# A change to a kernel

A Trainium2 kernel in raw Bass. Each change is traced through the code before it is run; then its result is given, and at the end why.

## The inputs

The reference program's inputs, by name, type and shape:

~~~text
x: float32 [3125, 256]
src: int32 [50000]
dst: int32 [50000]
edge_attr_2: float32 [50000, 2]
L0_gnn_W_forward: float32 [64, 256]
L0_gnn_W_reverse: float32 [64, 256]
L0_gnn_attn_forward: float32 [1, 4, 64]
L0_mix_Wq: float32 [4, 256, 256]
L0_mix_Wk: float32 [4, 256, 256]
L0_mix_Wv: float32 [4, 256, 256]
L0_mix_Wo: float32 [4, 256, 256]
L0_mix_bo: float32 [4, 256]
L0_mix_ln1_g: float32 [4, 256]
L0_mix_ln1_b: float32 [4, 256]
L0_mix_W1: float32 [4, 256, 1024]
L0_mix_b1: float32 [4, 1024]
L0_mix_W2: float32 [4, 1024, 256]
L0_mix_b2: float32 [4, 256]
L0_mix_ln2_g: float32 [4, 256]
L0_mix_ln2_b: float32 [4, 256]
L0_ffn_gate_w: float32 [256, 8]
L0_ffn_gate_b: float32 [8]
L0_ffn_W1: float32 [8, 256, 512]
L0_ffn_b1: float32 [8, 512]
L0_ffn_W2: float32 [8, 512, 256]
L0_ffn_b2: float32 [8, 256]
L1_gnn_weight: float32 [512, 256]
L1_gnn_bias: float32 [256]
L1_mix_w_qkv: float32 [256, 768]
L1_mix_b_qkv: float32 [768]
L1_mix_kln_g: float32 [32]
L1_mix_kln_b: float32 [32]
L1_mix_vln_g: float32 [32]
L1_mix_vln_b: float32 [32]
L1_mix_w1: float32 [256, 256]
L1_mix_b1: float32 [256]
L1_mix_w2: float32 [256, 256]
L1_mix_b2: float32 [256]
L1_ffn_Wr: float32 [256, 8]
L1_ffn_br: float32 [8]
L1_ffn_W1: float32 [8, 256, 256]
L1_ffn_b1: float32 [8, 256]
L1_ffn_g1: float32 [8, 256]
L1_ffn_be1: float32 [8, 256]
L1_ffn_m1: float32 [8, 256]
L1_ffn_v1: float32 [8, 256]
L1_ffn_W2: float32 [8, 256, 256]
L1_ffn_b2: float32 [8, 256]
L1_ffn_g2: float32 [8, 256]
L1_ffn_be2: float32 [8, 256]
L1_ffn_m2: float32 [8, 256]
L1_ffn_v2: float32 [8, 256]
L1_ffn_Wo: float32 [8, 256, 256]
L1_ffn_bo: float32 [8, 256]
~~~

## The kernel

This version passes the check below. Parts that the changes do not touch are left out, as marked.

~~~python
from contextlib import ExitStack, contextmanager
import concourse.bass as bass
from concourse import mybir
F32 = mybir.dt.float32
R32 = mybir.dt.float32r
I32 = mybir.dt.int32
ALU = mybir.AluOpType
ACT = mybir.ActivationFunctionType
AX = mybir.AxisListType
P = 128
D = 256
H = D // P
N = 3125
TP = 125
NT = N // TP
GT = 5
NG = NT // GT
TS = TP + 1
E = 50000
CH = 128
NCH = 400
RW = 100
RR = NCH // RW
CG = 10
NCG = NCH // CG
GC = CG // 2
PR = CG // 2
NPR = NCH // 2
W = 48
WS = 128
NW = 25
NP = NW * WS
MH = 4
MF = 64
TW = 2 * MF + 2 * MH
# ... lines 36 to 52 left out
def loop(engine, count, *tallies):
    start = [(t.base, t.n) for t, _ in tallies]
    with engine.Fori(0, count) as i:
        for (t, per), (b, n) in zip(tallies, start):
            t.base, t.n = i * per + (b + n), 0
        yield i
        for t, per in tallies:
            assert t.n == per, (t.n, per)
    for (t, per), (b, n) in zip(tallies, start):
        t.base, t.n = b, n + count * per
NL = 4
AH = 8
AD = D // AH
FF = 4 * D
FT = FF // P
NE = 8
MT = 4
SUB = ((0, 3), (3, 2))
A_SCALE = float(AD) ** -0.25
MW = MF + MH
KW = D + 1
# ... lines 74 to 79 stand in the diff
UB = 2
NU = NCH // UC
T_MOE = NT
TURN_LAG = 8
ACT_GO = 2 + MH
T_L1 = T_MOE + NT
T_FFN1 = T_L1 + NT
F_LAYER = 2 * FT * NG
F_MOE = NL * F_LAYER
NUN = 32
UT = 2 * P
F_RET = F_MOE + NUN * MT
F_FFN1 = F_RET + NG * 2 * 4
Y_MOE = NT
Y_EXP = Y_MOE + NT
Q_MOE = NG
Q_ROWS = Q_MOE
Q_L1 = Q_ROWS + NG
Q_FFN1 = Q_L1
# ... lines 99 to 119 left out
def build(nc, ctx, a, out):
    def sem(name):
        return ctx.enter_context(nc.semaphore(name))
    def sb(name, shape, dt=F32, scope=ctx):
        return scope.enter_context(nc.sbuf_tensor(name, shape, dt))
# ... lines 125 to 130 left out
    spill = dram("spill", (NCG, P, CG * MW))
# ... lines 132 to 136 left out
    z = sb("z", [TP, NT, D])
    srcT = sb("srcT", [P, NCH + 2 * CG], I32)
    relT = sb("relT", [P, NCH + UC])
    restT = sb("restT", [P, NCH])
    base_i = sb("base_i", [1, NPR], I32)
    posT = sb("posT", [P, NCH])
    slot_i = sb("slot_i", [1, RW], I32)
    side = sb("side", [TP, 2, RW])
    rest_i = sb("rest_i", [1, 1], I32)
    dinv = sb("dinv", [TP, NT])
    lng = sb("lng", [P, NL, 2, H])
    lnb = sb("lnb", [P, NL, 2, H])
    b1c = sb("b1c", [P, NL, FT])
    b1s = sb("b1s", [P, NL, FT])
    st6 = sb("st6", [TP, GT, 6])
    mv = sb("mv", [TP, GT, 2])
    ve = sb("ve", [TP, GT])
    sd = sb("sd", [TP, GT])
    rstd = sb("rstd", [TP, GT])
    m12 = sb("m12", [TP, 2, NT])
    si = sb("si", [P, 2 * NT], I32)
    r7 = sb("r7", [TP, 3, NT])
    hn = sb("hn", [TP, GT, D])
    s0 = ExitStack()
    bns = sb("bns", [P, NE, 4, H], F32, s0)
    bne = sb("bne", [P, 2, 4, H], F32, s0)
    s0a = ExitStack()
    bnraw = sb("bnraw", [2 * 5 * NE, D], F32, s0a)
    bnp = sb("bnp", [P, 2, 5, NE * H], F32, s0a)
    bnh = sb("bnh", [P, 2, NE * H], F32, s0a)
    ohs1 = sb("ohs1", [P, WS], R32, s0a)
    iow1 = sb("iow1", [P, WS], F32, s0a)
    s0a.close()
    g1 = sb("g1", [TP, G_RING, D], F32, s0)
    g_sq = sb("g_sq", [TP, D], F32, s0)
    w_bn = sb("w_bn", [TP, NT, 6], F32, s0)
    w_mv = sb("w_mv", [TP, NT, 2], F32, s0)
    ss, ssr, w_ve, w_nm, w_rs, w_nr = [sb(k, [TP, NT], F32, s0) for k in ("ss", "ssr", "w_ve", "w_nm", "w_rs", "w_nr")]
    w_half = sb("w_half", [TP, 1], F32, s0)
    s0.close()
    hT = [sb(f"hT{k}", [P, H, GT, TS], R32) for k in range(2)]
    gf = sb("gf", [P, 2, 3 * TS])
    s0 = ExitStack()
    qT = sb("qT", [P, H, D], F32, s0)
    s0.close()
# ... lines 182 to 195 left out
    pa = ctx.enter_context(nc.psum_tensor("pa", [P, 3, 512], F32))
    pb = ctx.enter_context(nc.psum_tensor("pb", [P, 2, 512], F32))
# ... lines 198 to 203 left out
    m1 = sb("m1", [P, GC, MW], F32, sg)
    m2 = sb("m2", [P, 2, GC, MW], F32, sg)
# ... lines 206 to 223 left out
    wfr = sb("wfr", [MF, 2, D], F32, s1)
    att = sb("att", [MH, MF], F32, s1)
    attT = sb("attT", [MF, MH], F32, s1)
    wcf = sb("wcf", [P, H, TW], F32, s1)
    wcat = [sb(f"wcat{k}", [P, H, TW], R32, s1) for k in range(2)]
    s1_low = sb("s1_low", [P, 7264], F32, s1)
    trow = sb("trow", [TP, NT, TW], F32, s1)
    x_bn = sb("x_bn", [TP, NT, 6], F32, s1)
    x_mv = sb("x_mv", [TP, NT, 2], F32, s1)
    x_ve = sb("x_ve", [TP, NT], F32, s1)
    x_nm = sb("x_nm", [TP, NT], F32, s1)
    x_rs = sb("x_rs", [TP, NT], F32, s1)
    x_nr = sb("x_nr", [TP, NT], F32, s1)
    x_half = sb("x_half", [TP, GT], F32, s1)
    posf = sb("posf", [RW, RR, CH], F32, s1)
    wrapf = sb("wrapf", [RW, RR, CH], F32, s1)
    row_i = sb("row_i", [P, 1], I32, s1)
    rowf = sb("rowf", [P, 1], F32, s1)
    g_base, g_slot, g_node, g_first, g_end = [sb(k, [RW, 1], F32, s1) for k in ("g_base", "g_slot", "g_node", "g_first", "g_end")]
    g_thr = sb("g_thr", [RW, NT - 1], F32, s1)
    g_cmp = sb("g_cmp", [RW, NT - 1], F32, s1)
    g_diag = sb("g_diag", [RW, RW], F32, s1)
    s1.close()
# ... lines 247 to 253 stand in the diff
    ohs = sb("ohs", [P, WS], F32, s3)
    iow = sb("iow", [P, WS], F32, s3)
    acc = sb("acc", [MF + 1, MH + 1, NP], F32, s3)
    gout = sb("gout", [TP, 2, D], F32, s3)
    den = sb("den", [TP, 2, 2, MH], F32, s3)
    um = sb("um", [TP, TP], F32, s3)
    tri = sb("tri", [P, NE, NE], F32, s3)
    idi = sb("idi", [TP, NT], I32, s3)
    s3.close()
    s5 = ExitStack()
    qs = sb("qs", [TP, NT, D], F32, s5)
    hk = sb("hk", [TP, 2, GT, KW + 1], F32, s5)
    ks = sb("ks", [TP, 2, GT, D], F32, s5)
    rT = [sb(f"rT{k}", [P, H, GT, TS], R32, s5) for k in range(2)]
    nT = [sb(f"nT{k}", [P, H, 3, TS], R32, s5) for k in range(2)]
    s5r = ExitStack()
    wqkr = sb("wqkr", [P, H, 2 * D], F32, s5r)
    s5r.close()
    wqk = [sb(f"wqk{k}", [P, H, 2 * D], R32, s5) for k in (1, 0)][::-1]
# ... lines 273 to 275 left out
    w1 = [sb(f"w1{k}", [P, H, FF], R32, s5) for k in (1, 0)][::-1]
# ... lines 277 to 279 left out
    w2 = [sb(f"w2{k}", [P, FT, D], R32, s5) for k in (1, 0)][::-1]
    mo = [sb(f"mo{k}", [P, H, D], R32, s5) for k in range(2)]
    cs = sb("cs", [P, H, KW], F32, s5)
    cm = sb("cm", [P, H, P], F32, s5)
    bqb = sb("bqb", [TP, D], F32, s5)
    bor = sb("bor", [1, 2, D], F32, s5)
    b2r = sb("b2r", [2, 2, D], F32, s5)
    b2h = sb("b2h", [2, D], R32, s5)
    b2x = sb("b2x", [P, 2, D], R32, s5)
    minus = sb("minus", [P, TP], R32, s5)
    two_rows = sb("two_rows", [P, 1], F32, s5)
    quarter = sb("quarter", [1, P], F32, s5)
    wv = sb("wv", [P, H, D], F32, s5)
    wo = sb("wo", [P, H, D], F32, s5)
    kmx = sb("kmx", [TP, D], F32, s5)
    kmy = sb("kmy", [TP, D], F32, s5)
    kmt = sb("kmt", [P, H], F32, s5)
    kmr = sb("kmr", [P, 2, H], F32, s5)
    kmd = sb("kmd", [P, H], F32, s5)
    corr = sb("corr", [P, H], F32, s5)
    cr = sb("cr", [P, H], F32, s5)
    qm = sb("qm", [TP, GT * AH], F32, s5)
    qr = sb("qr", [TP, GT * AH], F32, s5)
    mhalf = sb("mhalf", [TP, GT], F32, s5)
    n_bn, h_bn = [sb(f"{k}_bn", [TP, GT, 6], F32, s5) for k in "nh"]
    n_mv, h_mv = [sb(f"{k}_mv", [TP, GT, 2], F32, s5) for k in "nh"]
    n_ve, h_ve = [sb(f"{k}_ve", [TP, GT], F32, s5) for k in "nh"]
    n_nm, h_nm = [sb(f"{k}_nm", [TP, GT], F32, s5) for k in "nh"]
    n_rs, h_rs = [sb(f"{k}_rs", [TP, GT], F32, s5) for k in "nh"]
    n_nr, h_nr = [sb(f"{k}_nr", [TP, GT], F32, s5) for k in "nh"]
    s5.close()
    s5.close()
    sg.close()
    s6m = ExitStack()
    e1 = sb("e1", [P, 3, H, MT * P], F32, s6m)
    e2 = sb("e2", [P, NE, MT, D], F32, s6m)
    hid = sb("hid", [P, MT, UT], F32, s6m)
    hn2 = sb("hn2", [TP, GT, D], F32, s6m)
    xtT = sb("xtT", [P, 2, H, UT], F32, s6m)
    be6 = sb("be6", [P, NE, D], F32, s6m)
    xtok = sb("xtok", [P, 4, D], F32, s6m)
    yo = sb("yo", [P, 2, D], F32, s6m)
    b1r = sb("b1r", [P, NE, MT], F32, s6m)
    b1u = sb("b1u", [P, NUN, MT], F32, s6m)
    tabi = sb("tabi", [P, 2 * NUN], I32, s6m)
    uei = sb("uei", [1, NUN], I32, s6m)
# ... lines 326 to 414 left out
    wbank = [pa[:, 0], pa[:, 1], pa[:, 2], pb[:, 0], pb[:, 1]]
# ... lines 416 to 459 left out
    def bursts(m):
        k = NGA * UG + 5 * m
        at = k + UG - m % UG
        return (range(k, at), range(at, k + 5)) if m < NMA else (range(0), range(0))
    def chunk_landed(k):
        b = k % (UB * UG)
        return s[f"rw{b}"], (32 * len(range(b, NT, 4)) if b < 4 else past.get(f"rw{b}", 0)) + 16 * (k // (UB * UG) + 1)
    def chunk_used(k):
        n, c = divmod(k, UG)
        return (s["win_ps"], NPR + n + 1) if c == UG - 1 else (s["ch_used"], past["ch_used"] + n * (UG - 1) + c + 1)
    def groups_added(n):
        return NPR + PR + 2 * n
# ... lines 472 to 484 left out
    for n in ("stage x_ld edge_ld w_ld const pool_w dve_w dve_go act_go pe_go "
              "mvr sdr hn_ready t_ps t_hi t_lo y_ps y_used row_st "
              "settle_DVE settle_PE settle_Pool settle_SP settle_Activation gat0 gat1 msg_ready msg_st0 msg_st1 "
              "msg_ld0 msg_ld1 msg_one oh_ready wm_ready ax_ready win_ps win_used "
              "g_ps g_used out_st "
              "up_ps gf_done f_hi f_lo act_used "
              "sm_ld bo_ld b2_ready wq_ld wvo_ld w1_ld w2_ld wq_hi wq_lo bq_go bq_ps bq_ev w1_hi w1_lo b1_ps b1_ready w1b w2_hi w2_lo "
              "n_st n_rs n_ap n_T n_hi n_lo h_st h_rs h_ap h_T h_hi h_lo q_sm q_T q_hi q_lo m_ps m_add "
              "kp_ps k_ev qp_ps q_ev kmax km_T km_red km_d km_go bc_ps k_sub k_corr k_exp q_sub q_exp "
              "t_acc cs_up tn_go tn_T ta_go cx_ps cx_go mo_ps mo_hi mo_lo d_ps d_add "
              "xin_ld p6_ld lg_go ex_go cw_go e_ready "
              "t1_st0 t1_st1 t1_st2 t1_st3 t1_st4 z_ready p7_ld kv_go sq_go kv_ready pe7 dve7 g7 "
              "ra_ld ra_used ra_oh ra_mm ra_w rb_ld rb_in rb_oh rb_mm rb_w rb_sum "
              "cwt cwg_in row_go rw0 rw1 rw2 rw3 rw4 rw7 o1_ready "
              "p9_ld f_ld0 f_ld1 f_split bn_go act9").split():
        s[n] = sem(n)
    past = {}
    for new, old, value in (("e_ld0", "wq_ld", 128), ("e_ld1", "bo_ld", 128), ("e_ld2", "wvo_ld", 128), ("e_ld3", "sm_ld", 320),
                            ("row2_st0", "row_st", 32 * NG + 16), ("row2_st1", "x_ld", 32), ("x_ld1", "p7_ld", 0), ("x_ld2", "p9_ld", 0),
                            ("x_ld3", "f_ld0", 0), ("x_ld4", "f_ld1", 0), ("be6_ld", "w_ld", 48),
# ... lines 505 to 511 stand in the diff
        s[new], past[new] = s[old], value
    block = ctx.enter_context(nc.Block())
    xg = a["x"].rearrange("(g t p) d -> g p t d", g=NG, p=TP)
    og = out.rearrange("(g t p) d -> g p t d", g=NG, p=TP)
    def x_loaded(g):
        return s[f"x_ld{g}"] if g else s["x_ld"]
    def by_rows(dst, src_):
        for rows in (slice(0, 112), slice(112, TP)):
            yield dst[rows], src_[rows]
    def stage_end(eng, n):
        eng.drain().then_inc(s["stage"], 1)
        eng.wait_ge(s["stage"], 5 * n)
    def settle(eng):
        eng.sem_inc(s["settle_" + eng.engine.name], 1)
    def slot_free(t, j):
        return t + (2, 0, 1, 1, 1)[j]
    def hi_lo_products(ps, lhs, rhs, first=True, last=True):
        for n, (l, r) in enumerate(((0, 0), (0, 1), (1, 0))):
            mm = nc.tensor.matmul(ps, lhs(l), rhs(r), start=first and n == 0, stop=last and n == 2)
# ... lines 531 to 538 left out
    def expert_of(values, u):
        return bass.ds(values[u], 1)
# ... lines 541 to 575 left out
    def _(sp):
# ... lines 577 to 586 left out
        def edge_rows(to, flat, first, n, at=0, size=row, k=1):
            sp.dma_start(to[first:first + n, at * k:(at + size) * k],
                         flat[(first * row + at) * k:((first + n - 1) * row + at + size) * k].rearrange("(p e) -> p e", p=n)
                         ).then_inc(s["edge_ld"], 16)
        def pad_rows(to, flat, k=1):
# ... lines 592 to 640 left out
        def up_load(l):
            sp.dma_start(w1r[:, :, :], a["L0_mix_W1"][l].rearrange("(h p) n -> p h n", p=P)).then_inc(s["w1_ld"], 16)
        def down_load(l):
            sp.dma_start(w2r[:, :, :], a["L0_mix_W2"][l].rearrange("(c p) n -> p c n", p=P)).then_inc(s["w2_ld"], 16)
        def store_message(i):
            sp.wait_ge(s["msg_ready"], i + 1)
            sp.dma_start(spill[i // 2][:, i % 2 * GC * MW:(i % 2 + 1) * GC * MW],
                         m2[:, i % 2].rearrange("p c f -> p (c f)")).then_inc(s[f"msg_st{i % 2}"], 16)
        down_load(0)
        for i in range(MSG_HEAD):
            if i + 1 < NL:
                sp.wait_ge(s["b1_ps"], i + 1)
                bias_load(NL - 2 - i)
            store_message(i)
        for k, (l, g) in enumerate(slots):
            if g == 0 and l + 1 < NL:
                sp.wait_ge(s["qp_ps"], 3 * NG * (l + 1))
                sp.wait_ge(s["kp_ps"], 3 * NG * (l + 1))
                sp.wait_ge(s["mo_ps"], l + 1)
                sp.wait_ge(s["b2_ready"], l)
                layer_loads(l + 1)
            for i in range(MSG_SLOT[g]):
                if i == 2 and g == NG - 1 and l + 1 < NL:
                    sp.wait_ge(s["up_ps"], F_LAYER * (l + 1))
                    up_load(l + 1)
                    sp.wait_ge(s["act_used"], F_LAYER * (l + 1) + 4)
                    down_load(l + 1)
                store_message(msg_first[k] + i)
# ... lines 669 to 685 stand in the diff
                sp.wait_ge(s["ra_used"], n + 1)
                sp.dma_start(msg[:, 0].rearrange("p c f -> p (c f)"),
                             spill[bass.ds(n, 1)].rearrange("o p c -> p (o c)")).then_inc(s["ra_ld"], 16)
        stage_end(sp, 3)
        for e in range(NE):
            sp.dma_start(e2[:, e, :, :],
                         a["L0_ffn_W2"][e].rearrange("(c p) n -> p c n", p=P)).then_inc(s[f"e_ld{e // 2}"], 16)
            if e == 0:
                sp.dma_start(be6[:, :, :].rearrange("p e d -> p (e d)"),
                             a["L0_ffn_b2"].rearrange("(o e) d -> o (e d)", o=1).to_broadcast([P, NE * D])).then_inc(s["be6_ld"], 16)
                sp.dma_start(b1r[:, :, :], a["L0_ffn_b1"].rearrange("e (c p) -> p e c", p=P),
                             allow_slow_non_contiguous=True).then_inc(s["be6_ld"], 16)
            if e < NG:
                sp.wait_ge(s["hn_ready"], T_MOE + (e + 1) * GT + 1)
                for to, of in by_rows(table2.rearrange("(g t p) c -> g p t c", g=NG, p=TP)[e], gate_rows(e)[:, :, :]):
                    sp.dma_start(to, of).then_inc(s[f"row2_st{e % 2}"], 16)
        def p9(out_, in_):
            sp.dma_start(out_, in_).then_inc(s["p9_ld"], 16)
        for n in range(2):
# ... lines 705 to 708 left out
        sp.wait_ge(s["tab_go"], past["tab_go"] + 1)
# ... lines 710 to 717 left out
        for u in range(NUN):
            for i in range(2):
                sp.wait_ge(s["yo_go"], past["yo_go"] + 2 * u + i + 1)
# ... lines 721 to 772 left out
    def _(pool):
# ... lines 774 to 801 left out
        def fetch(i):
# ... lines 803 to 806 left out
            for c in range(GC):
                pool.indirect_dma_start(out=gat[:, i % 2, c, :], out_offset=None, in_=table0,
                                        in_offset=bass.IndirectOffsetOnAxis(ap=srcT[:, i * GC + c:i * GC + c + 1], axis=0)
                                        ).then_inc(s[f"gat{i % 2}"], 16)
        def n_root(l, g, part):
# ... lines 812 to 814 left out
            me.link(pool, nc.gpsimd.tensor_tensor(n_rs[:, j], n_ve[:, j], mhalf[:, j], ALU.pow))
            nc.gpsimd.tensor_tensor(n_nr[:, j], n_nm[:, j], n_rs[:, j], ALU.mult).then_inc(s["n_rs"], 1)
        def h_root(l, g, part):
# ... lines 818 to 820 left out
            me.link(pool, nc.gpsimd.tensor_tensor(h_rs[:, j], h_ve[:, j], mhalf[:, j], ALU.pow))
            nc.gpsimd.tensor_tensor(h_nr[:, j], h_nm[:, j], h_rs[:, j], ALU.mult).then_inc(s["h_rs"], 1)
        me(nc.gpsimd.memset(mhalf[:, :], -0.5))
# ... lines 824 to 827 left out
        def fetch_next(i):
            if i + 2 < 2 * NCG:
# ... lines 830 to 839 left out
                fetch_next(g - 1)
        for l in range(NL):
            more = l + 1 < NL
            if l:
                n_root(l, NG - 1, 1)
            for part in range(2):
                h_root(l, 0, part)
            for g in range(NG):
                i = msg_first[group(l, g)]
                if more and g:
                    n_root(l + 1, g - 1, 1)
                fetch_next(i)
                if g + 1 < NG:
                    for part in range(2):
                        h_root(l, g + 1, part)
                fetch_next(i + 1)
                if more:
                    n_root(l + 1, g, 0)
                for n in range(2, MSG_SLOT[g]):
# ... lines 859 to 866 stand in the diff
        def weigh_hots(n):
            if n == 0:
# ... lines 869 to 874 stand in the diff
                                        ex[:, cols, 0:MH - 1].unsqueeze(3).to_broadcast([P, k, MH - 1, W]),
# ... lines 876 to 883 stand in the diff
                me(nc.gpsimd.tensor_tensor(z[:, t, :], z[:, t, :], xin[:, t, :], ALU.add))
        me(nc.gpsimd.memset(tri[:, :, :], 1.0))
        me(nc.gpsimd.memset(um[:, :], 1.0))
        me(nc.gpsimd.memset(bnh[:, :, :], -0.5))
        me(nc.gpsimd.iota(idi[:, :], pattern=[[TP, NT]], base=0, channel_multiplier=1))
        me.join(pool)
        me(nc.gpsimd.affine_select(out=tri[:, :, :], in_=tri[:, :, :], compare_op=ALU.is_ge, fill=0.0,
                                   base=-1, pattern=[[1, NE], [-1, NE]], channel_multiplier=0))
        me(nc.gpsimd.affine_select(out=um[:, :], in_=um[:, :], compare_op=ALU.is_ge, fill=0.0,
                                   base=-1, pattern=[[1, TP]], channel_multiplier=-1))
        me.join(pool)
        pool.nop().then_inc(s["const"], 1)
        stage_end(pool, 3)
        for n in range(NT + 3):
            if n < NT:
                pool.wait_ge(s["g_used"], n + 1)
                nc.gpsimd.tensor_tensor(z[:, n, :], z[:, n, :], gout[:, n % 2, :], ALU.add).then_inc(s["z_add"], 1)
            if n >= 3:
                t = n - 3
                pool.wait_ge(s["z_ve"], past["z_ve"] + 2 * (t + 1))
                me.link(pool, nc.gpsimd.tensor_tensor(rs6[:, 2, t:t + 1], rs6[:, 0, t:t + 1], mhalf[:, 0:1], ALU.pow))
                me.join(pool)
                nc.gpsimd.tensor_tensor(rs6[:, 3, t:t + 1], rs6[:, 1, t:t + 1], rs6[:, 2, t:t + 1], ALU.mult).then_inc(s["z_nr"], 1)
        for b in range(2):
            pool.wait_ge(s[f"row2_st{b}"], past[f"row2_st{b}"] + 32 * len(range(b, NG, 2)))
        pool.wait_ge(s["tab_go"], past["tab_go"] + 2)
        for u in range(NUN):
            if u >= 2:
                pool.wait_ge(s["xg_T"], past["xg_T"] + u - 1)
            for i in range(2):
                pool.indirect_dma_start(out=xtok[:, u % 2 * 2 + i, :], out_offset=None, in_=table2,
                                        in_offset=bass.IndirectOffsetOnAxis(ap=tabi[:, 2 * u + i:2 * u + i + 1], axis=0)
# ... lines 916 to 919 left out
        for i in range(2):
            pool.wait_ge(s[f"yo_st{i}"], past[f"yo_st{i}"] + 16 * NUN)
        for t in range(NT):
            if t >= 4:
                pool.wait_ge(s["cg_used"], past["cg_used"] + t - 3)
            for k in range(2):
                pool.indirect_dma_start(out=cg_rows(t, k), out_offset=None, in_=yslots,
                                        in_offset=bass.IndirectOffsetOnAxis(ap=si[:, k * NT + t:k * NT + t + 1], axis=0)
                                        ).then_inc(s[f"cg_ld{t % 4}"], 16)
        with pool.If(rest_flag(pool) == 1):
            for j in range(GT):
                pool.wait_ge(s[f"t1_st{j}"], 32 * NG)
            with pool.Fori(0, NU) as n:
                pool.wait_ge(s["rb_in"], n + 1)
                settle(pool)
                for c in range(UC):
                    pool.indirect_dma_start(out=x_rows[:, 0, c, :].bitcast(F32), out_offset=None, in_=table1,
                                            in_offset=bass.IndirectOffsetOnAxis(ap=idx1[:, c:c + 1], axis=0)
                                            ).then_inc(s["rb_ld"], 16)
            pool.wait_ge(s["rb_sum"], 1)
        def fetch_groups(groups):
            for k in range(groups.start * UG, groups.stop * UG):
# ... lines 942 to 944 left out
                at = edge_group(n) * UG + c
                pool.indirect_dma_start(out=x_rows[:, n % UB, c, :].bitcast(F32), out_offset=None, in_=table1,
                                        in_offset=bass.IndirectOffsetOnAxis(ap=srcT[:, at:at + 1], axis=0)
# ... lines 948 to 977 left out
    def _(pe):
# ... lines 979 to 999 left out
        for w in range(2):
            for h in range(H):
                nc.tensor.transpose(pb[:, 0, (w * H + h) * MF:(w * H + h + 1) * MF],
                                    wfr[:, w, h * P:(h + 1) * P], ident[0:MF, 0:MF])
        nc.tensor.transpose(pb[0:MF, 1, 0:MH], att[:, :], ident[0:MH, 0:MH]).then_inc(s["pe_go"], 1)
# ... lines 1005 to 1049 left out
        def down(F, f, tiles, rhs, first, last, banks=unit_banks[0]):
# ... lines 1051 to 1099 left out
        def mix_product(l, g, p):
# ... lines 1101 to 1104 left out
            ring.used = (s["m_add"], J + 1)
# ... lines 1106 to 1302 left out
        pe.wait_ge(s["dve_go"], 5 + RR)
        nc.tensor.transpose(pb[0:MH, 0, 0:P], hmax[:, :], ident[:, :]).then_inc(s["pe_go"], 1)
        pe.wait_ge(s["dve_go"], 6 + RR)
        nc.tensor.matmul(pb[:, 1, 0:MH], ones[0:MH, :], hd4[:, :], start=True, stop=True).then_inc(s["pe_go"], 1)
        pe.wait_ge(s["dve_go"], 7 + RR)
        for _ in range(9):
            nc.tensor.matmul(pt[:, 0, 0:P], ones[:, :], ones[:, :], start=True, stop=True)
        for n in range(NCG):
            b = n % 2
            pe.wait_ge(s["msg_one"], n + 1)
            for q in range(PR):
                pe.wait_ge(s["wm_ready"], 2 * n + (1 if q < 2 else 2))
                pe.wait_ge(s["ax_ready"], n * PR + q + 1)
                if n:
                    pe.wait_ge(s["win_used"], (n - 1) * PR + q + 1)
                if q == 0:
                    if n >= 2:
                        pe.wait_ge(s["deg_used"], past["deg_used"] + (n - 1) * PR)
                    hots = ohd[:, b].rearrange("p (q k) w -> p q k w", k=2)
                    for k in range(2):
# ... lines 1323 to 1329 stand in the diff
            pe.wait_ge(s["win_used"], NPR)
            with pe.Fori(0, NCG * NW) as w:
                for c in range(CG):
                    pe.wait_ge(s["ra_oh"], w * CG + (c + 1))
                    nc.tensor.matmul(pb[0:MF + 1, 0, 0:MH * WS], msg[:, 0, c, 0:MF + 1],
                                     ohr.rearrange("p k w -> p (k w)"), start=c == 0, stop=c == CG - 1)
                    nc.tensor.matmul(pg[0:MF + 1, 0, 0:WS], msg[:, 0, c, 0:MF + 1], ohs[:, :],
                                     start=c == 0, stop=c == CG - 1).then_inc(s["ra_mm"], 1)
        stage_end(pe, 3)
        def turn_sums(t):
            if t >= 3:
                pe.wait_ge(s["g_used"], t - 2)
            for k in range(MH + 1):
                last = nc.tensor.transpose(pa[0:TP, t % 3, k * (MF + 1):(k + 1) * (MF + 1)],
                                           acc[:, k, t * TP:(t + 1) * TP], ident[0:MF + 1, 0:MF + 1])
            last.then_inc(s["g_ps"], 1)
        def x_cols(g, u, k, r):
            first, n = SUB[u]
            return xT[r][:, bass.ds(g, 1) if not isinstance(g, int) else slice(g, g + 1), k,
# ... lines 1349 to 1375 left out
        for g in range(NG):
            pe.wait_ge(s["hot_w"], past["hot_w"] + (g + 1) * GT)
# ... lines 1378 to 1382 left out
        def x_turn(u):
            pe.wait_ge(s[f"xg_ld{u % 2}"], past[f"xg_ld{u % 2}"] + 32 * (u // 2 + 1))
            if u >= 2:
                pe.wait_ge(s["xg_up"], past["xg_up"] + u - 1)
# ... lines 1387 to 1391 left out
        def expert_up(u, f):
            F = F_MOE + u * MT + f
            pe.wait_ge(s["xg_up"], past["xg_up"] + u + 1)
            pe.wait_ge(s[f"uw_ld{u % 3}"], past[f"uw_ld{u % 3}"] + 16 * (u // 3 + 1))
# ... lines 1396 to 1400 left out
        def expert_down(u, f):
            F = F_MOE + u * MT + f
            pe.wait_ge(s["gf_done"], F + 3)
            if f == 0 and u >= 2:
                pe.wait_ge(s["yo_go"], past["yo_go"] + 2 * (u - 1))
# ... lines 1406 to 1418 left out
        pe.wait_ge(s["tab_go"], past["tab_go"] + 1)
        experts = unit_experts(mybir.EngineType.PE)
        for b in range(4):
            pe.wait_ge(s[f"e_ld{b}"], past[f"e_ld{b}"] + 32)
        pe.wait_ge(s["tab_go"], past["tab_go"] + 2)
# ... lines 1424 to 1458 left out
        with pe.If(rest_flag(pe) == 1):
            with pe.Fori(0, NU * NT) as w:
# ... lines 1461 to 1466 left out
        def chunk_sums(q, to):
# ... lines 1468 to 1474 left out
            last.then_inc(s["win_ps" if c == UG - 1 else "ch_used"], 1)
# ... lines 1476 to 1486 left out
        def kv_sums(t):
            pe.wait_ge(s["kv_ready"], t + 1)
            j = t % GT
            at = {"start": t == 0, "stop": t == NT - 1}
            for h in range(H):
                nc.tensor.matmul(s_banks[h][:, 0:P + 1], kv[:, 4 * j + h, 0:P], kv[:, 4 * j + 2 + h, 0:P + 1], **at)
            nc.tensor.matmul(v_bank[:, 0:D].rearrange("p (h c) -> p h c", h=H), ones[0:TP, :], kv[:, 4 * j + 2:4 * j + 4, 0:P], **at
# ... lines 1494 to 1659 left out
    def _(act):
# ... lines 1661 to 1758 left out
        def w1_upper(l):
            act.wait_ge(*((s["w1_ld"], 16 * l) if l else (s["w1b"], 16 * NL)))
# ... lines 1761 to 1765 left out
        def w2_upper(l):
            act.wait_ge(s["w2_ld"], 16 * (l + 1))
# ... lines 1768 to 1844 left out
            act.wait_ge(s["mo_ps"], l + 1)
            nc.scalar.activation(mo[0][:, :, :], b_bank.rearrange("p (h d) -> p h d", h=H), ACT.Copy).then_inc(s["mo_hi"], 1)
            for part in range(2):
                h_apply(l, 0, part)
            for p in range(2):
                h_upper(l, 0, p)
            mix_hidden(l, 0, 0)
            for g in range(NG):
                mix_slot(l, g)
        stage_end(act, 2)
        nc.scalar.activation(ex[:, 0, 0:1], ones[:, 0:1], ACT.Exp).then_inc(s["act_go"], 1)
        nc.scalar.activation(acc[:, MH, :], ones[0:MF + 1, 0:1].to_broadcast([MF + 1, NP]), ACT.Copy,
                             scale=0.0).then_inc(s["act_go"], 1)
        act.wait_ge(s["act_go"], 1)
        act.wait_ge(s["dve_go"], 7 + RR)
        for h in range(MH):
            nc.scalar.activation(ex[:, :, h], score[:, :, h], ACT.Exp, bias=hmb[:, h:h + 1]).then_inc(s["act_go"], 1)
        act.wait_ge(s["act_go"], 2 + MH)
        for n in range(NCG):
# ... lines 1864 to 1869 stand in the diff
        stage_end(act, 3)
        for n in range(NT + 1):
            if n < NT:
                act.wait_ge(s["z_nr"], past["z_nr"] + n + 1)
                if n >= 2 * GT:
                    if n % GT == 0:
                        act.wait_ge(s[f"row2_st{n // GT % 2}"], past[f"row2_st{n // GT % 2}"] + 32 * (n // GT // 2))
                    act.wait_ge(s["t_ps"], T_MOE + n - GT + 1)
                nc.scalar.activation(gate_rows(n // GT)[:, n % GT, :], z[:, n, :], ACT.Identity, bias=rs6[:, 3, n:n + 1],
                                     scale=rs6[:, 2, n:n + 1]).then_inc(s["hn_ready"], 1)
            if n:
                act.wait_ge(s["t_ps"], GT + T_MOE + n)
                if n >= 3:
                    act.wait_ge(s["y_ps"], Y_MOE + n - 2)
                nc.scalar.activation(hn_T(n - 1)[:, :, 0:TP], pt[:, (n - 1) % 2, 0:H * P].rearrange("p (h c) -> p h c", h=H)[:, :, 0:TP],
                                     ACT.Copy).then_inc(s["t_hi"], 1)
        act.wait_ge(s["ex_go"], 1)
        nc.scalar.activation(lg6[:, :, :], lg6[:, :, :], ACT.Exp).then_inc(s["ex_go"], 1)
        for g in range(NG):
# ... lines 1889 to 1893 left out
        act.wait_ge(s["b1_go"], past["b1_go"] + 1)
# ... lines 1895 to 1901 left out
        act.wait_ge(s["yo_go"], past["yo_go"] + 2 * NUN)
        act.wait_ge(s["y_ps"], Y_EXP + 2 * NUN)
        for i in range(2):
            act.wait_ge(s[f"yo_st{i}"], past[f"yo_st{i}"] + 16 * NUN)
# ... lines 1906 to 1953 left out
        def unit_hidden(F, f, to, n, func, bias, scale=1.0, free=None):
# ... lines 1955 to 1975 left out
        def split_upper(w, part):
# ... lines 1977 to 1980 left out
            at = slice(part * 3, part * 3 + 3)
            nc.scalar.activation(fw[w % 2][0][:, at, :], fraw[:, at, :], ACT.Copy).then_inc(s["e_ready"], 1)
# ... lines 1983 to 2045 left out
    def _(dve):
# ... lines 2047 to 2080 left out
        nc.vector.tensor_copy(attT[:, :], pb[0:MF, 1, 0:MH]).then_inc(s["dve_go"], 1)
        for w in range(2):
            for h in range(H):
                me(nc.vector.tensor_copy(wcf[:, h, w * MW:w * MW + MF], pb[:, 0, (w * H + h) * MF:(w * H + h + 1) * MF]))
        dve.wait_ge(s["pe_go"], 2)
        for w in range(2):
            for h in range(H):
                me(nc.vector.tensor_copy(wcf[:, h, w * MW + MF:(w + 1) * MW],
# ... lines 2089 to 2127 left out
        def edge_outside(part):
            if part == 0:
                me.link(dve, nc.vector.tensor_scalar(tmpf[:, :, :], relf[:, :, :], 0.0, None, ALU.is_lt))
                me.link(dve, nc.vector.scalar_tensor_tensor(flat(restf), flat(relf), float(W), flat(tmpf), ALU.is_ge, ALU.max))
# ... lines 2132 to 2200 left out
        def zt(t, n=1):
            part = z[:, t:t + n, :] if isinstance(t, int) else z[:, bass.ds(t, n), :]
            return part.rearrange("p o d -> p (o d)") if n == 1 else part
        def tile_of(x, t, lo, hi):
            part = x[:, t:t + 1, lo:hi] if isinstance(t, int) else x[:, bass.ds(t, 1), lo:hi]
# ... lines 2206 to 2224 left out
        me(nc.vector.memset(srcT[:, NCH:NCH + 2 * CG], 0))
# ... lines 2226 to 2246 left out
        def h_stats(l, g, part):
            G, (first, n) = group(l, g), SUB[part]
            dve.wait_ge(s["m_add"], 3 * G + 2 + part)
# ... lines 2250 to 2281 left out
        def mix_add(l, g, p):
# ... lines 2283 to 2285 left out
            nc.vector.tensor_tensor(zs(t, n), zs(t, n), two(mix_bank(l, g, p), n), ALU.add).then_inc(s["m_add"], 1)
        def ffn_add(l, g, t):
# ... lines 2288 to 2292 left out
            at = z[:, g * GT + t, :]
            nc.vector.tensor_tensor(at, at, d_banks[(G * GT + t) % 3][0:TP, 0:D], ALU.add).then_inc(s["d_add"], 1)
# ... lines 2295 to 2396 left out
        def message(i):
# ... lines 2398 to 2401 left out
            weight = [dirT[:, k, i * GC:(i + 1) * GC].unsqueeze(2).to_broadcast([P, GC, MW]) for k in range(2)]
            me(nc.vector.tensor_tensor(m1[:, :, :], gat[:, b, :, 0:MW], weight[0], ALU.mult))
            me(nc.vector.tensor_tensor(m2[:, b], gat[:, b, :, MW:2 * MW], weight[1], ALU.mult))
# ... lines 2405 to 2407 left out
            me(nc.vector.scalar_tensor_tensor(score[:, i * GC:(i + 1) * GC, :], m2[:, b, :, MF:MW], 0.2, m2[:, b, :, MF:MW], ALU.mult, ALU.max))
        def score_max(k):
            first, last = (msg_first[group(k, 0)] if k else 0), (msg_first[group(k + 1, 0)] if k + 1 < NL else 2 * NCG)
# ... lines 2411 to 2592 left out
        dve.wait_ge(s["pe_go"], 5 + RR)
        nc.vector.scalar_tensor_tensor(hmb[:, :], pb[:, 1, 0:MH], -1.0, ones[:, 0:MH], ALU.mult, ALU.mult).then_inc(s["dve_go"], 1)
        def one_hots(n):
            nc.vector.tensor_tensor(ohd[:, n % 2], iota[:, 0:W].unsqueeze(1).to_broadcast([P, CG, W]),
                                    relT[:, n * CG:(n + 1) * CG].unsqueeze(2).to_broadcast([P, CG, W]),
                                    ALU.is_equal).then_inc(s["oh_ready"], 1)
        def window_starts(n):
            return nc.values_load_multi_w_load_instructions(
                base_i[0:1, n * PR:(n + 1) * PR], engines=[mybir.EngineType.DVE], min_val=0, max_val=N - 1,
                skip_runtime_bounds_check_because="stage 1 clamps every window's start to 0..N - 1")[1]
        def add_windows(n, starts):
            for q, at in enumerate(starts):
                dve.wait_ge(s["win_ps"], n * PR + q + 1)
                if n * PR + q:
                    dve.wait_ge(s["win_used"], n * PR + q)
                nc.vector.tensor_tensor(acc[:, 0:MH, bass.ds(at, W)], acc[:, 0:MH, bass.ds(at, W)],
                                        wbank[q][0:MF + 1, 0:MH * W].rearrange("p (k n) -> p k n", k=MH),
                                        ALU.add).then_inc(s["win_used"], 1)
                if n * PR + q:
# ... lines 2612 to 2622 stand in the diff
                dve.wait_ge(s["act_go"], 2)
            add_windows(n, window_starts(n))
        dve.wait_ge(s["win_used"], NPR)
        dve.wait_ge(s["deg_used"], past["deg_used"] + NPR)
        dve.wait_ge(s["act_go"], 2 + MH)
        dve.nop().then_inc(s["win_used"], PR)
        def rest_one_hots(k, column, nodes, one_hot, free, ready):
            dve.wait_ge(free, k + 1)
            settle(dve)
            nc.vector.tensor_tensor(one_hot[:, 0:TP], nodes[:, 0:TP], restT[:, bass.ds(column, 1)].to_broadcast([P, TP]),
                                    ALU.is_equal).then_inc(ready, 1)
        with dve.If(rest_flag(dve) == 1):
            mr = Tally(s["ra_w"])
            dve.nop().then_inc(s["ra_mm"], 1)
            with loop(dve, NCG, (mr, 2 + (CG + 3) * NW)) as n:
                dve.wait_ge(s["ra_mm"], n * (NW * CG) + 1)
                dve.nop().then_inc(s["ra_used"], 1)
                dve.wait_ge(s["ra_ld"], n * 16 + 16)
                settle(dve)
                mr(nc.vector.memset(msg[:, 0, :, MF:MF + 1], 1.0))
# ... lines 2643 to 2645 left out
                with loop(dve, NW, (mr, CG + 3)) as w:
                    for c in range(CG):
                        dve.wait_ge(s["ra_mm"], (n * NW + w) * CG + (c + 1))
                        settle(dve)
                        mr.link(dve, nc.vector.tensor_tensor(ohs[:, :], iow[:, :], restT[:, bass.ds(n * CG + c, 1)].to_broadcast([P, WS]),
                                                             ALU.is_equal))
                        nc.vector.tensor_tensor(ohr, ohs[:, :].unsqueeze(1).to_broadcast([P, MH, WS]),
                                                ex[:, bass.ds(n * CG + c, 1), :].rearrange("p o h -> p (o h)").unsqueeze(2).to_broadcast([P, MH, WS]),
                                                ALU.mult).then_inc(s["ra_oh"], 1)
                    dve.wait_ge(s["ra_mm"], (n * NW + w) * CG + (CG + 1))
                    settle(dve)
                    at = acc[:, 0:MH, bass.ds(w * WS, WS)]
                    mr(nc.vector.tensor_tensor(at, at, pb[0:MF + 1, 0, 0:MH * WS].rearrange("p (k n) -> p k n", k=MH), ALU.add))
                    at = acc[:, MH:MH + 1, bass.ds(w * WS, WS)].rearrange("p o n -> p (o n)")
                    mr(nc.vector.tensor_tensor(at, at, pg[0:MF + 1, 0, 0:WS], ALU.add))
# ... lines 2661 to 2663 left out
        def by_feature(t):
            return pa[0:TP, t % 3, 0:(MH + 1) * (MF + 1)].rearrange("p (k f) -> p k f", k=MH + 1)
        def sums(t):
            dve.wait_ge(s["g_ps"], t + 1)
            ps = by_feature(t)
            me(nc.vector.tensor_scalar(den[:, t % 2, 0, :], ps[:, 0:MH, MF], 1e-10, None, ALU.add))
            summed = me.value
            me(nc.vector.tensor_scalar(dinv[:, t:t + 1], ps[:, MH, MF:MF + 1], 1.0, None, ALU.max))
# ... lines 2672 to 2700 left out
        for n in range(NT + 2):
            if n + 1 < NT:
                summed = sums(n + 1)
            if n >= 2:
                t = n - 2
                dve.wait_ge(s["z_add"], past["z_add"] + t + 1)
                me(nc.vector.bn_stats(st6[:, t % GT, :], zt(t)))
                spread = me.value
            if n < NT:
                dve.wait_ge(me.sem, inverted)
                nc.vector.tensor_tensor(gout[:, n % 2, :].rearrange("p (h f) -> p h f", h=MH), by_feature(n)[:, 0:MH, 0:MF],
                                        den[:, n % 2, 1, :].unsqueeze(2).to_broadcast([TP, MH, MF]), ALU.mult).then_inc(s["g_used"], 1)
# ... lines 2713 to 2797 left out
        dve.wait_ge(s["be6_ld"], past["be6_ld"] + 32)
        dve.wait_ge(s["pe_go"], 11 + RR)
        dve.wait_ge(s["tab_go"], past["tab_go"] + 1)
# ... lines 2801 to 2807 left out
        def x_keep(u):
            dve.wait_ge(s["xg_T"], past["xg_T"] + u + 1)
# ... lines 2810 to 2812 left out
        def keep_y(u):
            for i in range(2):
# ... lines 2815 to 2819 left out
                if u:
                    dve.wait_ge(s[f"yo_st{i}"], past[f"yo_st{i}"] + 16 * u)
                nc.vector.tensor_tensor(yo[:, i, :], y_banks[u % 2][i][:, 0:D],
                                        be6[:, expert_of(experts, u), :].rearrange("p o d -> p (o d)"), ALU.add).then_inc(s["yo_go"], 1)
# ... lines 2824 to 2867 left out
        def lower_rows(t):
            dve.wait_ge(s["t_hi"], T_L1 + t + 3)
            at = slice(t % GT * TS, t % GT * TS + TP)
            nc.vector.tensor_tensor(xT[1][:, t // GT, :, at], pt[:, t % 2, 0:H * P].rearrange("p (h c) -> p h c", h=H)[:, :, 0:TP],
                                    xT[0][:, t // GT, :, at], ALU.subtract).then_inc(s["t_lo"], 1)
        def table_lower(t):
            dve.wait_ge(s["tr_hi"], past["tr_hi"] + t + 1)
# ... lines 2875 to 2882 left out
        for g in range(NG):
            before = (g - 1) * GT
            for j in range(GT):
                t = g * GT + j
                dve.wait_ge(s[f"cg_ld{t % 4}"], past[f"cg_ld{t % 4}"] + 32 * (t // 4 + 1))
# ... lines 2888 to 2897 left out
                dve.wait_ge(s["cg_used"], past["cg_used"] + t + 1)
# ... lines 2899 to 2909 left out
        def one_hots1(n):
            if n < NGR:
                at = edge_group(n) * UG
                nc.vector.tensor_tensor(oh1[:, n % UB], iota[:, 0:TP].unsqueeze(1).to_broadcast([P, UG, TP]),
                                        posT[:, at:at + UG].unsqueeze(2).to_broadcast([P, UG, TP]), ALU.is_equal).then_inc(s["o1_ready"], 1)
# ... lines 2915 to 2925 left out
        def add_group(n, sums):
            at, g = window_start(n), edge_group(n)
            dve.wait_ge(s["win_ps"], NPR + n + 1)
            dve.wait_ge(s["win_used"], groups_added(n))
            for k in range(2):
                to = acc1[:, k:k + NT, :][:, bass.ds(at, 1), :].rearrange("p o d -> p (o d)")
# ... lines 2932 to 2952 left out
        dve.wait_ge(s["acc1_0"], past["acc1_0"] + 1)
        with dve.If(rest_flag(dve) == 1):
            mr = Tally(s["rb_w"])
            dve.nop().then_inc(s["rb_mm"], 1)
            with loop(dve, NU, (mr, 1 + 2 * NT)) as n:
                dve.wait_ge(s["rb_mm"], n * (NT * UC) + 1)
                settle(dve)
                nc.vector.tensor_copy(idx1[:, :], srcT[:, bass.ds(n * UC, UC)]).then_inc(s["rb_in"], 1)
# ... lines 2961 to 2964 left out
                with loop(dve, NT, (mr, 2)) as w:
# ... lines 2966 to 2969 left out
                    at_ = acc1[:, bass.ds(w, 1), :].rearrange("p o d -> p (o d)")
# ... lines 2971 to 3051 left out
        for h in range(H):
            at = slice(h * P, (h + 1) * P)
            rest = slice((1 - h) * P, (2 - h) * P)
            me(nc.vector.tensor_tensor(rwf[:, h, at], pa[:, h, at], ident[:, :], ALU.add))
# ... lines 3056 to 3088 left out
        def split_lower(w, part):
            dve.wait_ge(s["e_ready"], 2 * w + part + 1)
            at = slice(part * 3, part * 3 + 3)
            low = nc.vector.tensor_tensor(fw[w % 2][1][:, at, :], fraw[:, at, :], fw[w % 2][0][:, at, :], ALU.subtract)
# ... lines 3093 to 3112 left out
        def out_lower(h):
            t = TILES[h]
            dve.wait_ge(s["t_hi"], T_FFN1 + h + 3)
            at = slice(t % GT * TS, t % GT * TS + TP)
            nc.vector.tensor_tensor(xT[1][:, t // GT, :, at], pt[:, h % 2, 0:H * P].rearrange("p (h c) -> p h c", h=H)[:, :, 0:TP],
                                    xT[0][:, t // GT, :, at], ALU.subtract).then_inc(s["t_lo"], 1)
# ... lines 3119 to 3196 left out
~~~

## The check

Each version is built for the chip and then run in the instruction-level simulator with its race detector on. The run must end, and the outputs must be finite and agree with the reference within bounds. A version can fail by a data race, a semaphore race, a deadlock, NaN or inf, wrong values, a read of memory that it has not written, or a refusal by the build. The simulator fills memory that was never written with NaN and refuses most reads of bytes that still belong to an earlier tile. The race detector takes semaphore waits and drains, with what follows from them, as order. Queue order serves between TensorE's matmuls and transposes, except in the row-tile case below; on another engine it does not order a compute instruction's write after an earlier compute instruction's read, whatever the distance. It also counts as data races, when nothing orders them, two engines on one PSUM bank and 32-partition quadrant, reads included; two matmuls from different row tiles of one tiling mode into one bank and quadrant; and two Pool instructions in which different Q7 cores both read or both write the same 16 partitions, the cores being counted from each operand's start partition. A wait on an engine's compute instruction covers its earlier compute instructions. Most reads of SBUF or PSUM bytes last written under another tensor's name are refused, padding included.

## Change 1, to the kernel above

~~~diff
--- before.py
+++ after.py
@@ -74,6 +74,7 @@
 PAIRS = ((0, 2), (2, 1), (3, 2))
 RING = (0, 1, 2, 0, 1)
 MSG_HEAD = 4
+MSG_RING = 4
 MSG_SLOT = (3, 4, 4, 4, 4)
 UC = 2
 UG = RR
@@ -247,7 +248,7 @@
     s3 = ExitStack()
     xin = sb("xin", [TP, NT, D], F32, s3)
     ex = sb("ex", [P, NCH, MH], F32, s3)
-    msg = sb("msg", [P, 2, CG, MW], F32, s3)
+    msg = sb("msg", [P, MSG_RING, CG, MW], F32, s3)
     ohx = sb("ohx", [P, 2, CG, MH, W], F32, s3)
     ohd = sb("ohd", [P, 2, CG, W], R32, s3)
     ohd_one = sb("ohd_one", [P, MF + 1], R32, s3)
@@ -505,7 +506,8 @@
                             ("z_add", "tn_T", NL), ("z_ve", "cx_ps", NL), ("z_nr", "cx_go", NL), ("hot_w", "bq_ps", NL), ("b1_go", "bq_ev", NL), ("deg_used", "mo_ps", NL),
                             ("tab_go", "tn_go", NL), ("acc1_0", "ta_go", NL), ("xg_ld0", "gat0", 16 * GC * NCG), ("xg_ld1", "gat1", 16 * GC * NCG),
                             ("xg_T", "n_T", 3 * NG * NL), ("xg_up", "n_hi", 3 * NG * NL),
-                            ("yo_go", "m_add", 3 * NG * NL), ("uw_ld0", "msg_st0", 16 * NCG), ("uw_ld1", "msg_st1", 16 * NCG), ("uw_ld2", "msg_ld0", 8 * NCG), ("yo_st0", "w1_ld", 48), ("yo_st1", "w2_ld", 64),
+                            ("yo_go", "m_add", 3 * NG * NL), ("uw_ld0", "msg_st0", 16 * NCG), ("uw_ld1", "msg_st1", 16 * NCG), ("uw_ld2", "msg_ld0", 4 * NCG), ("msg_ld2", "w1_ld", 48), ("msg_ld3", "w2_ld", 64),
+                            ("yo_st0", "w1_ld", 48 + 4 * NCG), ("yo_st1", "w2_ld", 64 + 4 * NCG),
                             ("rw5", "gat0", 16 * GC * NCG + 16 * NUN), ("rw6", "gat1", 16 * GC * NCG + 16 * NUN), ("ch_used", "bc_ps", NL * NG),
                             ("cg_ld0", "rw0", 0), ("cg_ld1", "rw1", 0), ("cg_ld2", "rw2", 0), ("cg_ld3", "rw3", 0),
                             ("cg_used", "d_add", GT * NL * NG), ("tr_hi", "q_hi", 3 * NG * NL)):
@@ -669,17 +671,17 @@
         for b in range(2):
             sp.wait_ge(s[f"msg_st{b}"], 16 * NCG)
         stage_end(sp, 2)
-        for b in range(2):
+        for b in range(MSG_RING):
             sp.dma_start(msg[:, b].rearrange("p c f -> p (c f)"), spill[b]).then_inc(s[f"msg_ld{b}"], 16)
         for to, of in by_rows(xin[:, :, :], a["x"].rearrange("(t p) d -> p t d", p=TP)):
             sp.dma_start(to, of).then_inc(s["xin_ld"], 16)
         sp.dma_start(gw6[:, :, :], a["L0_ffn_gate_w"].rearrange("(h p) e -> p h e", p=P)).then_inc(s["p6_ld"], 16)
         sp.dma_start(lgb6[:, :], a["L0_ffn_gate_b"].rearrange("(o e) -> o e", o=1).to_broadcast([TP, NE])).then_inc(s["p6_ld"], 16)
-        with sp.Fori(1, NCG // 2) as i:
-            for b in range(2):
-                sp.wait_ge(s["win_ps"], (i * 2 + b - 1) * PR)
+        with sp.Fori(1, NCG // MSG_RING) as i:
+            for b in range(MSG_RING):
+                sp.wait_ge(s["win_ps"], (i * MSG_RING + (b - MSG_RING + 1)) * PR)
                 sp.dma_start(msg[:, b].rearrange("p c f -> p (c f)"),
-                             spill[bass.ds(i * 2 + b, 1)].rearrange("o p c -> p (o c)")).then_inc(s[f"msg_ld{b}"], 16)
+                             spill[bass.ds(i * MSG_RING + b, 1)].rearrange("o p c -> p (o c)")).then_inc(s[f"msg_ld{b}"], 16)
         with sp.If(rest_flag(sp) == 1):
             sp.wait_ge(s["win_ps"], NPR)
             with sp.Fori(0, NCG) as n:
@@ -859,8 +861,9 @@
                     fetch_next(i + n)
         stage_end(pool, 2)
         def ones_column(n):
-            pool.wait_ge(s[f"msg_ld{n % 2}"], 16 * (n // 2) + 16)
-            nc.gpsimd.memset(msg[:, n % 2, :, MF:MF + 1], 1.0).then_inc(s["msg_one"], 1)
+            b = n % MSG_RING
+            pool.wait_ge(s[f"msg_ld{b}"], past.get(f"msg_ld{b}", 0) + 16 * (n // MSG_RING + 1))
+            nc.gpsimd.memset(msg[:, b, :, MF:MF + 1], 1.0).then_inc(s["msg_one"], 1)
         nc.gpsimd.memset(acc[:, 0:2, :], 0.0).then_inc(s["const"], 1)
         ones_column(0)
         ones_column(1)
@@ -869,6 +872,8 @@
                 pool.wait_ge(s["act_go"], 1 + MH)
             pool.wait_ge(s["oh_ready"], n + 1)
             for at in (slice(0, 4), slice(4, CG)):
+                if n >= 2:
+                    pool.wait_ge(s["win_ps"], (n - 2) * PR + at.stop // 2)
                 cols = slice(n * CG + at.start, n * CG + at.stop)
                 k = at.stop - at.start
                 nc.gpsimd.tensor_tensor(ohx[:, n % 2, at, 0:MH - 1, :], ohd[:, n % 2, at, :].bitcast(F32).unsqueeze(2).to_broadcast([P, k, MH - 1, W]),
@@ -876,8 +881,8 @@
                                         ALU.mult).then_inc(s["wm_ready"], 1)
         for n in range(NCG):
             weigh_hots(n)
-            if n >= 2:
-                ones_column(n)
+            if n + 2 < NCG:
+                ones_column(n + 2)
             if n == 0:
                 pool.wait_ge(s["xin_ld"], 32)
             for t in range(n * NT // NCG, (n + 1) * NT // NCG):
@@ -1323,7 +1328,7 @@
                         nc.tensor.matmul(pt[0:MF + 1, b, 0:PR * W].rearrange("p (q w) -> p q w", q=PR), ohd_one[:, :], hots[:, :, k, :],
                                          start=k == 0, stop=k == 1)
                 for c in (2 * q, 2 * q + 1):
-                    last = nc.tensor.matmul(wbank[q][0:MF + 1, 0:MH * W], msg[:, b, c, 0:MF + 1],
+                    last = nc.tensor.matmul(wbank[q][0:MF + 1, 0:MH * W], msg[:, n % MSG_RING, c, 0:MF + 1],
                                             ohx[:, b, c].rearrange("p k w -> p (k w)"), start=c == 2 * q, stop=c == 2 * q + 1)
                 last.then_inc(s["win_ps"], 1)
         with pe.If(rest_flag(pe) == 1):
@@ -1864,6 +1869,8 @@
             b = n % 2
             act.wait_ge(s["oh_ready"], n + 1)
             for q in range(PR):
+                if n >= 2:
+                    act.wait_ge(s["win_ps"], (n - 2) * PR + q + 1)
                 for c in (2 * q, 2 * q + 1):
                     last = nc.scalar.mul(ohx[:, b, c, MH - 1, :], ohd[:, b, c, :].bitcast(F32), ex[:, n * CG + c, MH - 1:MH])
                 last.then_inc(s["ax_ready"], 1)
@@ -2612,11 +2619,14 @@
                     dve.wait_ge(s["deg_used"], past["deg_used"] + n * PR + q)
                 degrees = acc[:, MH:MH + 1, bass.ds(at, W)].rearrange("p o n -> p (o n)")
                 nc.vector.tensor_tensor(degrees, degrees, pt[0:MF + 1, n % 2, q * W:(q + 1) * W], ALU.add).then_inc(s["deg_used"], 1)
+                if q == 1 and n + 2 < NCG:
+                    dve.wait_ge(s["wm_ready"], 2 * (n + 1))
+                    dve.wait_ge(s["ax_ready"], (n + 1) * PR)
+                    one_hots(n + 2)
         me.link(dve, nc.vector.tensor_copy(ohd_one[:, :], ones[:, 0:MF + 1]))
         one_hots(0)
+        one_hots(1)
         for n in range(NCG):
-            if n + 1 < NCG:
-                one_hots(n + 1)
             if n == 0:
                 me.link(dve, nc.vector.memset(acc[:, 2:MH, :], 0.0))
                 dve.wait_ge(s["const"], 4)
~~~

### Trace

1. Hunks in order.
 - `MSG_RING = 4` is a new constant.
 - `msg` goes from [P, 2, 10, 68] to [P, 4, 10, 68] F32 inside scope `s3`.
 - In the alias list, `uw_ld2` starts at `4 * NCG`, `msg_ld2`/`msg_ld3` are new on `w1_ld`/`w2_ld`, and `yo_st0`/`yo_st1` start 160 higher.
 - SP loads four slots first, then loops `Fori(1, 10)`.
 - Pool: `ones_column` uses `n % 4`, `weigh_hots` gains a `win_ps` wait, and ones run two groups ahead.
 - PE reads `msg[:, n % MSG_RING]`.
 - Act gains a `win_ps` wait.
 - DVE: `one_hots(n + 2)` moves inside `add_windows` at q == 1, with `one_hots(0)` and `one_hots(1)` before the loop.

2. Semaphore bases. `up_load` runs for l = 1..3, so `w1_ld` ends stage 2 at 48; `down_load` runs four times, so `w2_ld` ends at 64. Each ring slot gets 1 + 9 loads, or 160 = `4 * NCG`. So `msg_ld0` ends at 160, which is the new `uw_ld2` base, and `yo_st0`/`yo_st1` start at 208 and 224. All agree. The new increments follow `stage_end(sp, 2)`, so they cannot meet the stage 2 waits.

3. Does SP reload a slot too early? The wait is `(i * MSG_RING + (b - MSG_RING + 1)) * PR`. At i = 1, b = 0 it is 5: group 0 is done and group 4 enters slot 0. At i = 5, b = 2 it is 95: groups 0..18 are done, and group 22 replaces 18. At i = 9, b = 3 it is 180: group 35 is done, and 39 replaces it. `last.then_inc(s["win_ps"], 1)` sits on the matmul, and matmuls complete in order. Each reload is covered.

4. Ones column. `ones_column(38)` waits 48 + 16*10 = 208 on `msg_ld2`, its tenth load. PE waits `msg_one >= n + 1`, and the memsets are issued as 0, 1, 2, ... in order. The load for group n+2 needs `win_ps` (n-1)*5, which the second half of `weigh_hots(n)` has already awaited.

5. `ohx` reuse. The removed order was `one_hots(n+1)` behind `add_windows(n-1)`. Pool now waits (n-2)*5 + 2 for chunks 0..3 and (n-2)*5 + 5 for 4..9. Act waits (n-2)*5 + q + 1 for chunks 2q, 2q+1. Each is exactly the PE pair that read those columns, so these writes are ordered.

6. `ohd` reuse. `one_hots(n+2)` overwrites the buffer of group n. Its readers are Pool (`wm_ready` 2(n+1)), Act (`ax_ready` 5(n+1)) and the PE degree matmuls, issued before the q = 0 pair. DVE has waited for `win_ps` n*5 + 2 by then. All three are closed.

7. Can these waits form a cycle? At n = 0, DVE holds at q = 1 for `wm_ready` 2 and `ax_ready` 5; neither needs `win_ps`, and both need only `oh_ready` 1. At n = 20, Act and Pool need `win_ps` up to 95, already passed since DVE saw 102; `oh_ready` 21 came from `add_windows(18)`. At n = 38 and 39 no further one-hots are issued. No cycle is found.

8. Space and layout: `msg` grows by 2*680*4 = 5440 bytes per partition, and everything after it in `s3` moves up. Does anything outside `s3` have to survive in the bytes it now takes? Offsets from the common base follow, since `s3.close()` comes just before `s5 = ExitStack()`. For `s3`:
 - `xin` 25600, `ex` to 32000, `msg` now to 42880, `ohx` to 58240, `ohd` to 62080, `ohd_one` to 62340, `ohs` and `iow` to 63364.
 - `acc` 5*3200*4 = 64000, to 127364; `gout` to 129412; `den`, `um`, `tri`, `idi` to 130332.
 - Before the change, the end was 124892.

9. `s5` from the same base: `qs` 25600, `hk` to 35920, `ks` to 46160, `rT` to 56240, `nT` to 62288, `wqk` to 70480, `w1` to 86864, `w2` to 103248, `mo` to 107344, `cs` to 109400, `cm` and `bqb` to 111448, `bor` and `b2r` to 115544, `b2h` to 116568, `b2x` to 118616, `minus` to 119116, `two_rows` and `quarter` to 119632, `wv` and `wo` to 123728, `kmx` and `kmy` to 125776, five small tensors to 125824, `qm` and `qr` to 126144. Then `mhalf` occupies 126144..126164. Lines 273-275 and 277-279 are left out; `wqkr` has the open, allocate, close form, and raw weights of that form add nothing.

10. Who reads `mhalf` after stage 2? `me(nc.gpsimd.memset(mhalf[:, :], -0.5))` writes it in stage 2. After `stage_end(pool, 3)`, Pool executes `nc.gpsimd.tensor_tensor(rs6[:, 2, t:t + 1], rs6[:, 0, t:t + 1], mhalf[:, 0:1], ALU.pow)`. No printed stage 3 line rewrites `mhalf`; the Pool constants there include `tri`, `um`, `bnh` and `idi`. So the value must survive stage 3. Before the change `s3` ended at 124892, 1252 bytes below `mhalf`, so it did.

11. After the change, 126144 - 63364 = 62780 bytes into `acc`. Row k = 4 spans 51200..64000, so `mhalf` lies at row MH, from column 2895. Act writes that whole row: `nc.scalar.activation(acc[:, MH, :], ... scale=0.0)` on partitions 0..64. Column 2895 is also below N = 3125, so degrees are added there. Would allocation padding move the overlap away? Rounding each tensor to 32 bytes shifts these offsets by a few hundred bytes at most, while the overlap reaches 1220 bytes below the end of `acc`, with `gout` just above. The clash stays.

12. Is it a race or a refused read? The stage 2 memset, the Act write behind `stage_end(act, 2)` and the Pool read behind `stage_end(pool, 3)` are separated by drains and stage waits, so the accesses are ordered. The pow reads bytes last written under the name `acc`, which the check refuses; unrefused, the exponent would be a degree instead of -0.5.

13. Other places. SBUF total: `s3` now tops `s5` by about 3 KiB at most, and the total cannot be formed with sizes left out. The scope of `gw6` and `rs6` is not printed, so nothing is concluded from them.

14. Weighing: the ring, semaphores and one-hot handshakes all close. The certain fault is the layout one: enlarged `s3` slides `acc` over `mhalf`, and the first layer-norm pow after stage 3 should be refused. The remaining doubt is an unseen line that sets `mhalf` again or moves a scope base.

Verdict before the run: it reads memory that it has not written, or goes out of bounds (chance of passing: 13 in 100).

### Result

The version read memory that it had not written, or went out of bounds.

~~~text
RuntimeError: Attempt to read data for sbuf tensor mhalf (id: 169) accessed memory that's potentially conflicting with
  - acc (line 125, 
~~~

## Trying a fix

Steps 10 to 12 found this: `mhalf` (id 169) is the tensor read, `acc` the conflicting name; line 125 is the `sb` helper's, and the message is cut there. `acc` remains live for `turn_sums`, so resetting `mhalf` in place would corrupt it. `mhalf` needs bytes outside both scopes.

~~~diff
--- before.py
+++ after.py
@@ -155,4 +155,5 @@
     sd = sb("sd", [TP, GT])
     rstd = sb("rstd", [TP, GT])
+    mhalf = sb("mhalf", [TP, GT])
     m12 = sb("m12", [TP, 2, NT])
     si = sb("si", [P, 2 * NT], I32)
@@ -302,5 +303,4 @@
     qm = sb("qm", [TP, GT * AH], F32, s5)
     qr = sb("qr", [TP, GT * AH], F32, s5)
-    mhalf = sb("mhalf", [TP, GT], F32, s5)
     n_bn, h_bn = [sb(f"{k}_bn", [TP, GT, 6], F32, s5) for k in "nh"]
     n_mv, h_mv = [sb(f"{k}_mv", [TP, GT, 2], F32, s5) for k in "nh"]
~~~

`mhalf` now lies below every scope, so the -0.5 from stage 2 outlives `s3`, and the ring stays at four slots. The scopes keep a common base, raised by 20 bytes plus any padding, which could overflow a tight SBUF total. Another tensor in a left-out scope may be covered by the taller `s3` and show only now. Stage 3 already ran, so a pass is likelier than not. Chance of passing: 76 in 100.

The patched version passed the check.

The run confirms that `mhalf` outside `s5` ends the refused read; the patched version was not run on a chip. The patch cures the fault: `s3` can no longer reach those bytes, and no wait is added. It keeps the four-slot ring and the handshakes, and gives up up to 20 bytes, plus any padding, that `s5` no longer shares. The try went too far where it says that `mhalf` "needs bytes outside both scopes": any bytes that nothing else writes or still needs between the stage 2 memset and the last pow would do, such as bytes of an extended `s5` above the end of `s3` that no other tensor takes.

## Why change 1 failed

The rule that decides the case is the check's: most reads of bytes last written under another tensor's name are refused, this pow's among them, however well ordered. Before the change, counted without padding, `s3` ended 1252 bytes below `mhalf`; the 5440 bytes that `msg` gained moved `acc` over it.

A chip would likely be harmed (not run): on partitions 0..64 the exponent would be a degree.

The trace in hindsight. The forecast was right. Steps 8 to 11 decided it by laying `s3` and `s5` from one base; the offsets 126144, 127364, 124892 and column 2895 recount correctly.

Step 13 is false where it says "about 3 KiB at most": the printed tensors after `mhalf` bring `s5` to 126644, so `s3` at 130332 tops it by 3688 bytes. Step 7 is false where it says that both "need only `oh_ready` 1": for group 0 Pool also waits for `act_go` 1 + MH and Act for 2 + MH, but Act raises these itself with no wait on `win_ps`, so its conclusion stands.

Step 9 rested on left-out lines for the raw weights, and step 11 guessed the padding. The message settles that the clash survives both doubts. The patched version, which keeps the ring and handshakes, passes, so the check finds no fault in those.

To carry over. When a tensor grows inside a scope whose bytes a sibling scope reuses, add up both layouts. Look for a tensor of either scope that is still read after a tensor of the other, grown or only moved by the growth, has been written over its bytes.
